# A change to a kernel

A Trainium2 kernel in raw Bass. Each change is traced through the code before it is run; then its result is given, and at the end why.

## The inputs

From the reference program:

~~~python
kernel_name = 'mk_gnn_resnorm_d2_gnn_r8_540b69'
~~~

The reference program's inputs, by name, type and shape:

~~~text
x: float32 [12500, 32]
src: int32 [212500]
dst: int32 [212500]
edge_attr_32: float32 [212500, 32]
edge_attr_4: float32 [212500, 4]
L1_gnn_W1: float32 [32, 64]
L1_gnn_b1: float32 [64]
L1_gnn_W2: float32 [64, 256]
L1_gnn_b2: float32 [256]
L1_gnn_si_w0: float32 [8, 8]
L1_gnn_si_w1: float32 [8, 8]
~~~

## The kernel

This version passes the check below. Parts that the changes do not touch are left out, as marked.

~~~python
import itertools
import math
from contextlib import ExitStack
import concourse.bass as bass
from concourse import mybir
F32 = mybir.dt.float32
BF16 = mybir.dt.bfloat16
F16 = mybir.dt.float16
I32 = mybir.dt.int32
ALU = mybir.AluOpType
ACT = mybir.ActivationFunctionType
AX_X = mybir.AxisListType.X
RMAX = bass.bass_isa.ReduceOp.max
P = 128
TPG = 4
GPC = 4
TPC = TPG * GPC
SPC = 2
TPS = TPC // SPC
SW = 76
# ... lines 21 to 24 left out
CPP = 5
UW = 104
D3 = 96
RANGES = 3
HR = 33
HB = 14
KR = 5
# ... lines 32 to 38 stand in the diff
MUL = 8
HID = 64
WN = 4 * MUL * MUL
M0 = MUL
M1 = 9 * MUL
DM = M1 - M0
ALPHA = 0.25
C110 = 1.0 / 3.0 ** 0.5
SI_SCALE = 1.0 / MUL ** 0.5
EPS = 1e-5
def gnn_program(nc, x_d, src_d, dst_d, first_d, efT_d, sh_d, w1_d, b1_d, w2_d, si_d, out_d):
    n_out = out_d.shape[0]
    NPAD = x_d.shape[0]
    NP = NPAD // P
    CHUNKS = src_d.shape[0]
    TILES = CHUNKS * TPC
    GROUPS = CHUNKS * GPC
    WIDES = -(-(n_out + SW) // WIDE)
    SUMW = WIDES * WIDE
    NC = P
    SKIPS = -(-NP * D // WIDE)
    PAIRS = CHUNKS // 2
    PT = CPP * TPC + UPP * UT
    PATTERNS = -(-TILES // PT)
    U = PATTERNS * UPP
    DT = U * UT
    CG = (TILES - DT) // TPC
    LAST = TILES - UPP * UT
    REGULAR = (PATTERNS - 1) * PT
# ... lines 68 to 74 stand in the diff
    SPLITS = 2
# ... lines 76 to 82 stand in the diff
        return len(DVE_TILES) * (i // UT) + sum(t < i % UT for t in DVE_TILES)
    def act_evicts(i):
        return i - dve_evicts(i)
    def chunk_tile(n):
        return n // CPP * PT + n % CPP * TPC
    def unit_tile(u):
        return (u // UPP * PT + CPP * TPC if u < U - UPP else LAST) + u % UPP * UT
    SRC_LOADS = sum(1 + (unit_tile(n * UPP) % TPC != 0) + ((unit_tile(n * UPP) + UPP * UT) % TPC != 0)
# ... lines 91 to 98 left out
    def turn_of(g):
        tiles = TPC * (last_chunk_of(0, g) + 1)
        unit = max(u for u in range(U) if unit_tile(u) < tiles)
        chunk = max(n for n in range(CG) if chunk_tile(n) < tiles)
        return max(unit + 2, chunk_turn(chunk) + 1)
    groups_at = {turn_of(g): g for g in range(NG[0])}
    assert len(groups_at) == NG[0]
# ... lines 106 to 110 left out
    with ctx:
        def sb(name, shape, dt=F32):
            return ctx.enter_context(nc.sbuf_tensor(name, shape, dt))
        def sem(name):
            return ctx.enter_context(nc.semaphore(name))
        y_d = nc.dram_tensor("scaled_x_table", (NPAD, D), F32).ap()
        x1_d = nc.dram_tensor("x1_table", (NPAD, D), F32).ap()
        x_sb = sb("x_sb", [P, NP, D])
        CW = HR * RANGES * P // 2
# ... lines 120 to 122 left out
        sumT = [sumT_all[0:D3, :], sumT_all[0:DM, :]]
        deg = sb("deg", [P, NP])
        root = sb("root", [P, NP])
        dinv = sb("dinv", [P, NP])
        mean = sb("mean", [P, NP])
        var = sb("var", [P, NP])
        std = sb("std", [P, NP])
        x1T = [t[:, NC * D + TILES:NC * D + TILES + WIDE] for t in room]
        z_row = sb("z_row", [P, GB, D])
        z_sq = sb("z_sq", [P, GB, D])
        dst_i = sb("dst_i", [P, TILES], I32)
        dst_f = room[1][:, NC * D:NC * D + TILES]
        rel_b = sb("rel_b", [P, TILES], BF16)
# ... lines 136 to 140 left out
        prod_all = sb("prod_all", [P, 2, TPG, 6, MUL, MUL])
        prod = [prod_all[:, b] for b in range(2)]
        lane = sb("lane", [P, NC, TPC], BF16)
# ... lines 144 to 150 left out
        lane_i = sb("lane_i", [P, WIDE], I32)
        lane_f = sb("lane_f", [P, WIDE])
# ... lines 153 to 157 left out
        w1 = sb("w1", [P, GPC, HID])
        b1 = sb("b1", [2 * HID, 1])
        w2 = sb("w2", [P, WN])
        w2t = sb("w2t", [P, 4, MUL, MUL])
# ... lines 162 to 168 left out
        sh = [sb(f"sh{k}", [P, TPC, 4]) for k in range(2)]
        efT = [sb(f"efT{k}", [P, TPG * P]) for k in range(2)]
        oh_all = [sb(f"oh{k}", [P, TPC, SW]) for k in range(2)]
        oh = [[o[:] for o in oh_all]] * 2
        stage = sb("stage", [P, NP * D3 // 2])
        hi, lo = (stage[:, v * TILES // 2:(v + 1) * TILES // 2].bitcast(BF16) for v in range(2))
        table = stage[:].bitcast(BF16).rearrange("p (h f) -> p h f", f=D3)
        def staged(at, shape):
# ... lines 177 to 180 left out
            return stage[:, at:at + size].rearrange(f"p ({' '.join(names)}) -> p {' '.join(names)}",
                                                    **dict(zip(names, shape)))
        feat = [staged(k * TPC * 3 * MUL, (TPC, 3, MUL)) for k in range(2)]
        vec = [staged((2 + k) * TPC * 3 * MUL, (TPC, 3, MUL)) for k in range(2)]
        dots = staged(4 * TPC * 3 * MUL, (TPC, MUL, 3))
        msg = [staged(5 * TPC * 3 * MUL + k * TPC * M1, (TPC, M1)) for k in range(2)]
        hT = [sb(f"hT{b}", [P, TPG * P]) for b in range(2)]
        near_lanes = sb("near_lanes", [P, LW], F16)
        low_lanes = sb("low_lanes", [P, 3, 44], F16)
        wide_lane = near_lanes[:].bitcast(F32)[:, 0:WIDE]
        wide_oh = [prod[0].rearrange("p t b i o -> p (t b i o)")[:, 0:2 * WIDE].rearrange("p (t w) -> p t w", t=2)] * 2
        key = sb("key", [P, DT])
# ... lines 193 to 198 stand in the diff
        rows_u = sb("rows_u", [P, D3])
        parts = sb("parts", [P, D])
        ident_b = sb("ident_b", [P, P], BF16)
        flat = prod_all[:].rearrange("p b t c i o -> p (b t c i o)")
        flat1 = prod_all[:, 1].rearrange("p t c i o -> p (t c i o)")
        dsrc = flat[:, 0:DT].bitcast(I32)
        spread = [flat[:, b * LW // 2:(b + 1) * LW // 2].bitcast(BF16) for b in range(KR)]
        ohlow = lane[:].rearrange("p c t -> p (c t)")[:, 0:LR * OHS].rearrange("p (t l) -> p t l", l=OHS)
        assert LR * OHS <= NC * TPC and LR > KR
# ... lines 208 to 212 left out
        blocks = q_sb[:, 0:NP, :]
        picked = flat1[:, 0:HB * D].rearrange("p (h f) -> p h f", f=D)
        part_rows = flat1[:, 512:512 + HBS * D].rearrange("p (j f) -> p j f", f=D)
        ohhigh = flat1[:, 768:768 + NP]
        ohlowT = flat1[:, 896:896 + P // 2].bitcast(BF16)
        ohhi = z_sb[:, 0:64, :].rearrange("p c f -> p (c f)").bitcast(BF16)
        ohlo = q_sb[:, 0:64, :].rearrange("p c f -> p (c f)").bitcast(BF16)
# ... lines 220 to 234 stand in the diff
        ps_pos = ps[:, 7, P:P + U]
        ps_low = ps[:, 7, 0:P]
        ps_piece = [ps[:, 3 + j % 4, 0:HB * D] for j in range(HBS)]
        ps_deg = ps[:, 7, 0:NP]
        ps_count = ps[0:CHUNKS, 6, 0:TPC * TWIN]
        s_in = sem("s_in")
        s_xin = sem("s_xin")
# ... lines 242 to 276 left out
        s_mlane = sem("s_mlane")
        s_shp = sem("s_shp")
# ... lines 279 to 287 left out
        s_dacc = sem("s_dacc")
        s_blank = sem("s_blank")
        s_ohs = sem("s_ohs")
        s_turned = sem("s_turned")
        s_turnedc = sem("s_turnedc")
        s_piece = sem("s_piece")
        s_pick = sem("s_pick")
# ... lines 295 to 300 stand in the diff
        s_woh = [sem(f"s_woh{l}") for l in range(2)]
        s_wmm = [sem(f"s_wmm{l}") for l in range(2)]
        s_wadd = [sem(f"s_wadd{l}") for l in range(2)]
        s_zero = sem("s_zero")
        s_tr = [sem(f"s_tr{l}") for l in range(2)]
        s_ld = [sem(f"s_ld{l}") for l in range(2)]
        s_node = [sem(f"s_node{l}") for l in range(2)]
# ... lines 308 to 320 left out
        s_ft = sem("s_ft")
        s_prod = sem("s_prod")
        s_red = sem("s_red")
        s_msg = sem("s_msg")
# ... lines 325 to 328 left out
        def skip_pieces(q):
            return [(c, min(P, NP * D - c)) for c in range(q * WIDE, min(NP * D, (q + 1) * WIDE), P)]
        block = ctx.enter_context(nc.Block())
        rows_at = {last_chunk_of(1, g) + 3: g for g in range(NG[1] - 1)}
        @block.sync
        def _(sp):
            sp.dma_start(dst_i[:], dst_d).then_inc(s_in, 16)
            sp.dma_start(first_tile_i, dst_d[0:1, :].to_broadcast([P, TILES])).then_inc(s_in, 16)
            sp.dma_start(first_i[:], first_d.to_broadcast([P, GROUPS])).then_inc(s_in, 16)
# ... lines 338 to 361 left out
            for b in range(2):
                sp.dma_start(b1[b * HID:(b + 1) * HID, :], b1_d).then_inc(s_win, 16)
# ... lines 364 to 384 left out
            def load_edges(n):
                k = n % 2
                if n >= 2:
                    sp.wait_ge(s_msg, 2 * (n - 1))
                sp.dma_start(efT[k][:], efT_d[n]).then_inc(s_edge[k], 16)
                sp.dma_start(sh[k][:], sh_d[n]).then_inc(s_edge[k], 16)
# ... lines 391 to 418 left out
        def _(pool):
            pool.iota(lane_i[:], [[1, WIDE]], base=0, channel_multiplier=0).then_inc(s_pool_c, 1)
            pool.memset(bounds[:, 0:1], 1.0 - TWIN).then_inc(s_bounds, 1)
            pool.memset(bounds[:, 1:2], 1.0 - SW).then_inc(s_bounds, 1)
# ... lines 423 to 445 left out
            pool.memset(node_at, float(2 * WIDE)).then_inc(s_member, 1)
            pool.wait_ge(s_member, 1)
            for b in range(2):
                pool.memset(hT[b][HID:P, :], 0.0).then_inc(s_hT1, 1)
                pool.wait_ge(s_hT1, 2 * b + 1)
                pool.memset(hT[b][HID:HID + 1, :], 1.0).then_inc(s_hT1, 1)
# ... lines 452 to 454 left out
            def gather(layer, k, i, rows, table):
                loads = SPC if layer == 0 else 1
                pool.wait_ge(s_idx[layer][k], 16 * loads * i + 16 * loads)
                if not isinstance(i, int) or i:
                    if layer == 0:
                        pool.wait_ge(s_sum[0], 2 * i + k - 1)
# ... lines 461 to 465 left out
                else:
                    pool.wait_ge(s_sum[0], CG)
                    pool.wait_ge(s_table[1], 16 * NG[0])
                pool.sem_inc(s_begun[layer], 1)
# ... lines 470 to 483 left out
        def _(act):
            def clear_sums(layer):
                act.activation(sumT[layer], zero_b[0:sumT[layer].shape[0], 0:1].to_broadcast([sumT[layer].shape[0], SUMW]),
                               ACT.Copy).then_inc(s_zero, 1)
# ... lines 488 to 503 left out
            act.activation(table[:, :, 0:D], blocks, ACT.Copy).then_inc(s_high_part, 1)
            def middle_part():
                act.wait_ge(s_rest, 1)
                act.activation(table[:, :, D:2 * D], blocks, ACT.Copy).then_inc(s_mid_part, 1)
            def evict(u, t):
# ... lines 509 to 515 left out
                act.activation(counts[u % 2][:, :, t * TWIN:(t + 1) * TWIN].rearrange("p (r h) w -> p r h w", r=RANGES),
                               ps_ring[i % 2].rearrange("p r (h w) -> p r h w", w=TWIN),
                               ACT.Copy).then_inc(s_evict, 1)
            def take_rows(u):
# ... lines 520 to 523 left out
                act.activation(rows_u[:], ps_dense, ACT.Copy).then_inc(s_dsb, 1)
            def deviations(layer, g):
                cut = slice(starts[layer][g], starts[layer][g + 1])
# ... lines 527 to 546 left out
            for q in range(SKIPS):
                parts_of = skip_pieces(q)
                act.wait_ge(s_xt, q + 1)
                act.activation(x1T[q % 2][0:parts_of[-1][1], 0:P * len(parts_of)], ps_xt[0:parts_of[-1][1], 0:P * len(parts_of)],
                               ACT.Copy).then_inc(s_xtc, 1)
# ... lines 552 to 554 left out
                a, b = parts_of[0][0], sum(parts_of[-1])
                act.activation(x_flat[:, a:b], ps_si[:, 0:b - a], ACT.Copy).then_inc(s_sic, 1)
            def rectify(g):
# ... lines 558 to 564 left out
                act.activation(hT[b][0:HID, :], ps_h[b], ACT.Relu, bias=b1[b * HID:(b + 1) * HID, :]).then_inc(s_relu, 1)
            def scalars(n):
                k = n % 2
                act.wait_ge(s_g[1][k], 16 * TPC * (n // 2 + 1))
                if n >= 2:
                    act.wait_ge(s_prod, 2 * GPC * (n - 1))
                act.activation(feat[k][:, :, 0::2, :], xg[k][:, :, 0:MUL].unsqueeze(2).to_broadcast([P, TPC, 2, MUL]),
                               ACT.Copy).then_inc(s_scal, 1)
                act.activation(vec[k][:].rearrange("p t m i -> p t i m"),
                               xg[k][:, :, MUL:D].rearrange("p t (i m) -> p t i m", m=3), ACT.Copy).then_inc(s_scal, 1)
# ... lines 575 to 583 stand in the diff
            for n in range(CHUNKS):
                rectify(GPC * n)
                rectify(GPC * n + 1)
                scalars(n)
                if n + 1 < CHUNKS:
# ... lines 589 to 594 stand in the diff
        @block.tensor
        def _(pe):
            ohhi_v = ohhi[:, 0:NP * TPC].rearrange("p (c t) -> p c t", t=TPC)
            ohlo_v = ohlo[:, 0:NC * TPC].rearrange("p (c t) -> p c t", t=TPC)
            ohhi_w = ohhi[:, 2048:2048 + NP * TPC].rearrange("p (c t) -> p c t", t=TPC)
            ohlo_w = ohlo[:, 2048:2048 + NC * TPC].rearrange("p (c t) -> p c t", t=TPC)
            pe.wait_ge(s_pool_c, 15)
            for n in range(CHUNKS):
                if n % 4 == 0:
                    pe.wait_ge(s_toh, n // 4 + 1)
                mm = pe.matmul(ps_count, ones_at[:, CHUNKS - n:2 * CHUNKS - n],
                               oht[:, n // 4 % 4, n % 4].rearrange("p w t -> p (w t)"),
                               start=(n == 0), stop=(n == CHUNKS - 1))
                if n % 4 == 3:
                    mm.then_inc(s_tmm, 1)
            pe.wait_ge(s_near, 1)
            all_near = pe.value_load(near[0:1, 0:1], min_val=0, max_val=1)
            pe.matmul(ps_deg, zero_b[:], zero_b[:, 0:NP], start=True, stop=False)
            with pe.If(all_near == 1):
                for i in range(TWIN):
                    a, b = ((ohhi_v, ohlo_v), (ohhi_w, ohlo_w))[i % 2]
                    pe.wait_ge(s_ndoh, 3 * i + 10)
                    for t in range(TPC):
                        mm = pe.matmul(ps_deg, b[0:CHUNKS, :, t], a[0:CHUNKS, :, t], start=False, stop=False)
                    mm.then_inc(s_ndmm, 1)
            with pe.Else():
                with pe.Fori(0, PAIRS) as i:
                    for k, (a, b) in enumerate(((ohhi_v, ohlo_v), (ohhi_w, ohlo_w))):
                        pe.wait_ge(s_doh, 4 * i + 2 * k + 6)
                        for t in range(TPC):
                            mm = pe.matmul(ps_deg, b[:, :, t], a[:, :, t], start=False, stop=False)
                        mm.then_inc(s_dmm, 1)
            pe.matmul(ps_deg, zero_b[:], zero_b[:, 0:NP], start=False, stop=True).then_inc(s_degree, 1)
# ... lines 628 to 631 left out
            def wait_sums_bank():
                if chunks_in[0]:
                    pe.wait_ge(s_acc[0], SPC * chunks_in[0])
# ... lines 635 to 638 left out
            def window_sums(layer, rows, n):
                k = n % 2
                if layer == 0:
                    pe.wait_ge(s_g[0][k], 16 * TPC * (n // 2 + 1))
                else:
                    pe.wait_ge(s_msg, 2 * n + 2)
                pe.wait_ge(s_oh[layer], n + 1)
                if layer == 0:
                    wait_sums_bank()
                    chunks_in[0] += 1
                elif n >= 1:
                    pe.wait_ge(s_acc[1], SPC * n)
                for t in range(TPC):
                    mm = pe.matmul(ps_sum[layer][:, t // TPS, :], rows[:, t, :], oh[layer][k][:, t, :],
                                   start=(t % TPS == 0), stop=(t % TPS == TPS - 1))
                mm.then_inc(s_sum[layer], 1)
            def wide_sums(layer, rows, n, landed):
                HALVES = TPC // 2
                with pe.Fori(0, WIDES) as v:
                    if layer == 0:
                        pe.wait_ge(*landed)
                    else:
                        pe.wait_ge(s_msg, 2 * n + 2)
                    for m in range(HALVES):
                        pe.wait_ge(s_woh[layer], n * (WIDES * HALVES) + v * HALVES + m + 1)
                        for t in range(2):
                            mm = pe.matmul(ps_wide[layer], rows[:, 2 * m + t, :], wide_oh[layer][:, t, :],
                                           start=(m == 0 and t == 0), stop=(m == HALVES - 1 and t == 1))
                        mm.then_inc(s_wmm[layer], 1)
                pe.wait_ge(s_wmm[layer], (n + 1) * (WIDES * HALVES) + 1)
                pe.sem_inc(s_sum[layer], 1)
            def sums_to_rows(layer, g, gathered, dense):
                pe.wait_ge(s_acc[layer], SPC * gathered)
# ... lines 672 to 676 left out
                for b in range(sizes[layer][g]):
                    col = (starts[layer][g] + b) * P
                    mm = pe.matmul(ps_rows[layer][:, b * D:(b + 1) * D], sumT[layer][:, col:col + P],
                                   parts[0:D3, :] if layer == 0 else places[0:DM, :], start=True, stop=True)
                mm.then_inc(s_tr[layer], 1)
            def count_tile(i):
# ... lines 683 to 688 left out
                for r in range(RANGES):
                    mm = pe.matmul(ps_ring[i % 2][:, r, :], ohlow[:, i % LR, 0:P], spread[i % KR][:, r * RW:(r + 1) * RW],
                                   start=True, stop=True)
                mm.then_inc(s_count, 1)
            def apply_counts(u, share):
# ... lines 694 to 702 left out
                for h in range(NP * share // SHARES, NP * (share + 1) // SHARES):
                    mm = pe.matmul(ps_dense, counts[u % 2][:, h, :], table[:, h, :], start=(h == 0), stop=(h == NP - 1))
                if share == SHARES - 1:
                    mm.then_inc(s_apply, 1)
# ... lines 707 to 712 left out
            def turn(u):
                for t in range(UT):
# ... lines 715 to 720 left out
                    if t == 7:
                        for n in chunks_of(u):
                            window_sums(0, xg[n % 2], n)
                    if 1 <= u <= U and t >= 1:
                        apply_counts(u - 1, t - 1)
            def pick_rows(tile):
# ... lines 727 to 729 left out
                for j in range(HBS):
                    if j >= 4:
                        pe.wait_ge(s_pick, tile * (2 * HBS) + 2 * (j - 4) + 1)
                    for v in range(3):
                        mm = pe.matmul(ps_piece[j], ohlowT, table[:, j * HB:(j + 1) * HB, v * D:(v + 1) * D],
                                       start=(v == 0), stop=(v == 2))
                    mm.then_inc(s_piece, 1)
# ... lines 737 to 740 left out
            with pe.Else():
                pe.wait_ge(s_key, 7)
                pe.wait_ge(s_pos, 1)
                for b in range(7):
                    for c in range(WIDE // P):
                        mm = pe.matmul(ps[:, b, c * P:(c + 1) * P], zero_b[:], zero_b[:], start=True, stop=True)
                mm.then_inc(s_blank, 1)
                pe.wait_ge(s_blank, 1)
                pe.sem_inc(s_apply, U)
                pe.sem_inc(s_placed, U)
                pe.sem_inc(s_count, DT)
# ... lines 752 to 767 left out
            for q in range(SKIPS):
                if q >= 1:
                    pe.wait_ge(s_xtc, q)
                for b, (c, w) in enumerate(skip_pieces(q)):
                    mm = pe.transpose(ps_xt[0:w, b * P:(b + 1) * P], x_flat[:, c:c + w], ident[:])
                mm.then_inc(s_xt, 1)
# ... lines 774 to 776 left out
                for b, (c, w) in enumerate(skip_pieces(q)):
                    mm = pe.matmul(ps_si[:, b * P:b * P + w], x1T[q % 2][0:w, b * P:(b + 1) * P], si[0:w, 0:w],
                                   start=True, stop=True)
                mm.then_inc(s_si, 1)
            pe.wait_ge(s_sic, SKIPS)
            def hidden_pair(g, k, j, edges, first):
                if j == 0:
                    pe.wait_ge(s_edge[k], edges)
                if not first:
# ... lines 786 to 808 stand in the diff
                        if done is not None:
                            pe.wait_ge(s_ld[1], done + 1)
# ... lines 811 to 818 stand in the diff
                for k in range(2):
                    chunk(k, k, 32, k, lambda m: wide_sums(1, message_rows(m), m, None))
# ... lines 821 to 827 stand in the diff
        @block.vector
        def _(dve):
            steps = [0]
            def step(ins):
                steps[0] += 1
                ins.then_inc(s_dve_c, 1)
                dve.wait_ge(s_dve_c, steps[0])
            dve.wait_ge(s_in, 64)
            dve.tensor_tensor(rel_tile, dst_i[:], first_tile_i, ALU.subtract).then_inc(s_rel, 1)
            first_of = first_i[:].rearrange("p (m q) -> p m q", q=GPC // SPC)[:, :, 0:1]
            dve.tensor_tensor(rel_b[:].rearrange("p (m t) -> p m t", t=TPS), dst_i[:].rearrange("p (m t) -> p m t", t=TPS),
                              first_of.to_broadcast([P, CHUNKS * SPC, TPS]), ALU.subtract).then_inc(s_rel, 1)
            dve.wait_ge(s_pool_c, 1)
            step(dve.tensor_copy(lane_f[:], lane_i[:]))
            step(dve.tensor_copy(lane[:], lane_f[:, 0:NC].unsqueeze(2).to_broadcast([P, NC, TPC])))
            dve.wait_ge(s_rel, 2)
            def tile_one_hots(i):
                if i >= 4:
                    dve.wait_ge(s_tmm, i - 3)
                dve.tensor_tensor(oht[:, i % 4],
                                  rel_tile[:, 4 * TPC * i:4 * TPC * (i + 1)].rearrange("p (n t) -> p n t", t=TPC).unsqueeze(
                                      2).to_broadcast([P, 4, TWIN, TPC]),
                                  lane[:, 0:TWIN, :].unsqueeze(1).to_broadcast([P, 4, TWIN, TPC]),
                                  ALU.is_equal).then_inc(s_toh, 1)
            for i in range(4):
                tile_one_hots(i)
            dve.tensor_copy(near_lanes[:, 0:WIDE], lane_f[:]).then_inc(s_dve_c, 1)
            dve.tensor_scalar(near_lanes[:, WIDE:2 * WIDE], lane_f[:], float(WIDE), None, ALU.add).then_inc(s_dve_c, 1)
            dve.tensor_scalar(near_lanes[:, 2 * WIDE:LW], lane_f[:, 0:LW - 2 * WIDE], 2.0 * WIDE, None,
                              ALU.add).then_inc(s_dve_c, 1)
            dve.tensor_copy(low_lanes[:, :, 0:43], lane_f[:, 0:P + 1].rearrange("p (a b) -> p a b", b=43)).then_inc(s_dve_c, 1)
            steps[0] += 4
            slope = z_row[:].rearrange("p g f -> p (g f)")[:, 0:CHUNKS]
            rise = z_sq[:].rearrange("p g f -> p (g f)")[:, 0:SPC * CHUNKS]
            step(dve.tensor_scalar(slope, lane_f[:, 0:CHUNKS], -RISE, None, ALU.mult))
            step(dve.tensor_tensor(rise.rearrange("p (n v) -> p n v", v=SPC), first_of.rearrange("p (n v) o -> p n (v o)", v=SPC),
                                   slope.unsqueeze(2).to_broadcast([P, CHUNKS, SPC]), ALU.add))
# ... lines 865 to 875 left out
            step(dve.tensor_tensor(near_f[:, 3:4], near_f[:, 3:4], near_f[:, 4:5], ALU.mult))
            dve.wait_ge(s_member, 1)
            dve.wait_ge(s_din, 64)
            dve.tensor_tensor(tile_at, tile_at_i, tile_at_i[:, 0:1].to_broadcast([U, UT]), ALU.subtract).then_inc(s_tile_at, 1)
            dve.wait_ge(s_tile_at, 1)
            dve.tensor_tensor(node_at[:, 0:UT * TWIN].rearrange("u (t w) -> u t w", w=TWIN),
                              tile_at.unsqueeze(2).to_broadcast([U, UT, TWIN]),
                              lane_f[0:U, 0:TWIN].unsqueeze(1).to_broadcast([U, UT, TWIN]), ALU.add).then_inc(s_tile_at, 1)
# ... lines 884 to 886 left out
            step(dve.tensor_tensor(near_f[:, 2:3], near_f[:, 2:3], near_f[:, 3:4], ALU.mult))
# ... lines 888 to 894 left out
            def degree_one_hots(i, k, n):
                cols = slice(n * TPC, n * TPC + TPC) if isinstance(n, int) else bass.ds(n * TPC, TPC)
                for v, m, oht in ((hi, NP, ohhi), (lo, NC, ohlo)):
                    dve.tensor_tensor(halves(oht, k)[:, 0:m, :], v[:, cols].unsqueeze(1).to_broadcast([P, m, TPC]),
                                      lane[:, 0:m, :], ALU.is_equal).then_inc(s_doh, 1)
            with dve.If(all_near == 1):
# ... lines 901 to 917 left out
                for i in range(TWIN):
# ... lines 919 to 922 left out
                    dve.tensor_tensor(ahi[:, 0:NP, :], hi2[:, cut].unsqueeze(1).to_broadcast([CHUNKS, NP, TPC]),
                                      lane[0:CHUNKS, 0:NP, :], ALU.is_equal).then_inc(s_ndoh, 1)
                    dve.tensor_tensor(alo, lo2[:, cut].unsqueeze(1).to_broadcast([CHUNKS, NC, TPC]),
                                      lane[0:CHUNKS, 0:NC, :], ALU.is_equal).then_inc(s_ndoh, 1)
                    dve.wait_ge(s_ndoh, 3 * i + 8)
                    dve.tensor_tensor(ahi[:, 0:NP, :], ahi[:, 0:NP, :],
                                      count2[:, cut].unsqueeze(1).to_broadcast([CHUNKS, NP, TPC]),
                                      ALU.mult).then_inc(s_ndoh, 1)
# ... lines 931 to 952 left out
            step(dve.tensor_tensor(dinv[:], deg[:], mean[:], ALU.mult))
            dve.wait_ge(s_xin, 16)
            for q in range(SPLITS):
                c = slice(q * SC, (q + 1) * SC)
                dve.tensor_tensor(blocks[:, c, :], x_sb[:, c, :],
                                  dinv[:, c].unsqueeze(2).to_broadcast([P, SC, D]), ALU.mult).then_inc(s_scaled, 1)
            dve.memset(var[:], 1.0).then_inc(s_key, 1)
            dve.wait_ge(s_src, 16 * SRC_LOADS)
            dve.tensor_scalar(low[:].bitcast(I32), dsrc, P - 1, None, ALU.bitwise_and).then_inc(s_key, 1)
            dve.tensor_scalar(key[:].bitcast(I32), dsrc, 7, None, ALU.logical_shift_right).then_inc(s_key, 1)
            dve.wait_ge(s_key, 2)
            dve.tensor_copy(low[:], low[:].bitcast(I32)).then_inc(s_key, 1)
            dve.wait_ge(s_key, 3)
            dve.tensor_copy(high, key[:].bitcast(I32)).then_inc(s_key, 1)
            dve.wait_ge(s_key, 5)
            for to, of, offset in zip(counted_places(key), counted_places(high), counted_tiles(rel_tile)):
                dve.scalar_tensor_tensor(out=to, in0=of, scalar=float(TWIN), in1=offset, op0=ALU.mult,
# ... lines 970 to 975 left out
            dve.tensor_scalar(w2[:], w2[:], ALPHA, None, ALU.mult).then_inc(s_w2x, 1)
            dve.wait_ge(s_w2x, 2)
            dve.tensor_scalar(w2[:, 128:192], w2[:, 128:192], C110, None, ALU.mult).then_inc(s_w2x, 1)
            dve.scalar_tensor_tensor(out=si[:], in0=si[:], scalar=SI_SCALE, in1=ident[:], op0=ALU.mult,
                                     op1=ALU.add).then_inc(s_w2x, 1)
            dve.wait_ge(s_w2x, 4)
            w2v = w2[:].rearrange("p (c i o) -> p c i o", c=4, i=MUL)
            dve.tensor_copy(w2t[:, 0:2].rearrange("p c o i -> p c i o"), w2v[:, 1:3]).then_inc(s_w2x, 1)
            dve.tensor_copy(w2t[:, 2:4].rearrange("p c o i -> p c i o"), w2v[:, 0:4:3]).then_inc(s_w2x, 1)
            def tiles(t, first, count):
                if isinstance(first, int):
                    return t[:, first:first + count]
                return t[:, bass.ds(first, count)]
            def one_hots(layer, n):
# ... lines 990 to 999 stand in the diff
            def load_bases(tile):
                at = tile // TPG
                _, found = nc.values_load_multi_w_load_instructions(
                    first_i[0:1, at:at + GPC], engines=[mybir.EngineType.DVE], min_val=0, max_val=n_out,
                    skip_runtime_bounds_check_because="the first edges of spans point to nodes 0 to n_out, the padding's")
                return found[::GPC // SPC]
            def add_sums(layer, n, bases):
                dve.wait_ge(s_sum[layer], n + 1)
                for v in range(SPC):
                    if n or v:
                        dve.wait_ge(s_acc[layer], SPC * n + v)
                    at = bass.ds(bases[v], SW)
                    dve.tensor_tensor(sumT[layer][:, at], sumT[layer][:, at], ps_sum[layer][:, v, :],
                                      ALU.add).then_inc(s_acc[layer], 1)
            def add_wide_sums(layer, n, reduced=None, of=None):
                HALVES = TPC // 2
                dsts, first = (dst_f, n * TPC) if of is None else of
# ... lines 1017 to 1020 left out
                dve.tensor_copy(wide_lane, lane_f[:]).then_inc(s_wadd[layer], 1)
                with dve.Fori(0, WIDES) as v:
                    dve.wait_ge(s_wadd[layer], chain + 2 * v + 1)
                    for m in range(HALVES):
                        made = n * (WIDES * HALVES) + v * HALVES + m
                        dve.wait_ge(s_wmm[layer], made + 1)
                        dve.tensor_tensor(wide_oh[layer], tiles(dsts, first + 2 * m, 2).unsqueeze(2).to_broadcast([P, 2, WIDE]),
                                          wide_lane.unsqueeze(1).to_broadcast([P, 2, WIDE]),
                                          ALU.is_equal).then_inc(s_woh[layer], 1)
                    dve.wait_ge(s_woh[layer], made + 1)
                    dve.tensor_scalar(wide_lane, wide_lane, float(WIDE), None,
                                      ALU.add).then_inc(s_wadd[layer], 1)
                    dve.wait_ge(s_wmm[layer], made + 2)
                    at = bass.ds(v * WIDE, WIDE)
                    dve.tensor_tensor(sumT_all[0:(D, DM)[layer], at], sumT_all[0:(D, DM)[layer], at], ps_wide[layer], ALU.add).then_inc(s_wadd[layer], 1)
                dve.wait_ge(s_wadd[layer], chain + 2 * WIDES + 1)
                dve.sem_inc(s_acc[layer], SPC)
# ... lines 1038 to 1042 left out
            def spread_over(layer, t, g):
                return t[:, starts[layer][g]:starts[layer][g + 1]].unsqueeze(2).to_broadcast([P, sizes[layer][g], D])
            def fetch_rows(layer, g, z):
                dve.wait_ge(s_tr[layer], g + 1)
                rows = ps_rows[layer][:, 0:sizes[layer][g] * D].rearrange("p (h f) -> p h f", f=D)
                if layer == 0:
                    dve.tensor_tensor(z, rows, spread_over(0, dinv, g), ALU.mult).then_inc(s_ld[0], 1)
# ... lines 1050 to 1054 left out
            def centre(layer, g, z):
                cols = slice(starts[layer][g], starts[layer][g + 1])
                squares = z_sq[:, 0:sizes[layer][g], :]
# ... lines 1058 to 1060 left out
                dve.wait_ge(s_node[layer], link(layer, dve.scalar_tensor_tensor(
                    out=z, in0=spread_over(layer, mean, g), scalar=-1.0 / D, in1=z, op0=ALU.mult, op1=ALU.add)))
                dve.wait_ge(s_node[layer], link(layer, dve.tensor_tensor(squares, z, z, ALU.mult)))
                return dve.tensor_reduce(var[:, cols], squares, AX_X, ALU.add)
            def scale(layer, g, z, made):
                cols = slice(starts[layer][g], starts[layer][g + 1])
# ... lines 1067 to 1069 left out
                dve.tensor_tensor(blocks_of(layer, to, g), z, spread_over(layer, root, g), ALU.mult).then_inc(s_row[layer], 1)
            def normalise(layer, buffer):
# ... lines 1072 to 1077 left out
                dve.sem_inc(s_last[layer], 1)
# ... lines 1079 to 1088 left out
            def spread_tile(i):
                if i >= KR:
                    dve.wait_ge(s_count, i - KR + 1)
                dve.tensor_scalar(ohlow[:, i % LR, 0:P + 1], low_lanes[:, :, 0:43], low[:, i:i + 1], None,
                                  ALU.is_equal).then_inc(s_ohlow, 1)
                dve.tensor_scalar(spread[i % KR], near_lanes[:], key[:, i:i + 1], None, ALU.is_equal).then_inc(s_spread, 1)
# ... lines 1095 to 1112 left out
            def place_of(u):
                if u >= 1:
                    dve.wait_ge(s_placed, u)
                dve.tensor_scalar(place_u[:], lane_f[:, 0:UW], pos[:, u:u + 1], None, ALU.is_equal).then_inc(s_place, 1)
            def add_unit(u):
# ... lines 1118 to 1121 left out
                at = bass.ds(bases[u % 4], UW)
                dve.tensor_tensor(sumT_all[0:D3, at], sumT_all[0:D3, at], ps_unit, ALU.add).then_inc(s_dacc, 1)
                dense_adds[0] += 1
            def add_gathered(n, bases):
                dve.wait_ge(s_sum[0], n + 1)
                for v in range(SPC):
                    wait_adds()
                    at = bass.ds(bases[v], SW)
# ... lines 1130 to 1134 left out
            def add_picked_rows(m, t):
                tile = m * TPC + t
                dve.wait_ge(s_xrow, tile + 1)
                dve.tensor_tensor(ohlow[:, 0, 0:P], low[:, bass.ds(tile, 1)].to_broadcast([P, P]), lane_f[:, 0:P],
                                  ALU.is_equal).then_inc(s_ohs, 1)
                dve.tensor_tensor(ohhigh, high[:, bass.ds(tile, 1)].to_broadcast([P, NP]), lane_f[:, 0:NP],
                                  ALU.is_equal).then_inc(s_ohs, 1)
# ... lines 1142 to 1144 left out
                for j in range(HBS):
# ... lines 1146 to 1148 left out
                    dve.tensor_tensor(picked, ps_piece[j].rearrange("p (h f) -> p h f", f=D),
                                      ohhigh[:, j * HB:(j + 1) * HB].unsqueeze(2).to_broadcast([P, HB, D]),
                                      ALU.mult).then_inc(s_pick, 1)
# ... lines 1152 to 1157 left out
            for layer in range(2):
                dve.sem_inc(s_wmm[layer], 1)
            dve.wait_ge(s_key, 7)
            dve.wait_ge(s_pos, 1)
            with dve.If(all_near == 1):
                for u in range(U + 2):
                    for t in range(UT):
# ... lines 1165 to 1172 left out
                        if u == 0 and t == 4:
                            one_hots(0, 0)
                            one_hots(0, 1)
# ... lines 1176 to 1180 left out
                        if t == 1 and u >= 1:
                            for n in chunks_of(u - 1):
                                add_gathered(n, load_bases(chunk_tile(n)))
                        if t == 4 and u >= 1:
                            for n in chunks_of(u - 1):
                                if n + 2 < CG:
                                    one_hots(0, n + 2)
# ... lines 1188 to 1198 left out
            with dve.Else():
# ... lines 1200 to 1203 left out
                dve.sem_inc(s_xrow, 1)
                dve.wait_ge(s_zero, 1)
                dve.sem_inc(s_var[0], NG[0] - 1)
# ... lines 1207 to 1216 left out
                for n in range(CG // CPP * CPP, CG):
                    add_wide_sums(0, n, of=(dst_f, chunk_tile(n)))
                with dve.Fori(0, DT // TPC) as m:
                    with dve.Fori(0, TPC) as t:
                        add_picked_rows(m, t)
                    add_wide_sums(0, m + CG, of=(dst_c, m * TPC))
                dve.sem_inc(s_dacc, U)
# ... lines 1224 to 1231 stand in the diff
                if not first:
# ... lines 1233 to 1258 stand in the diff
            def reduce_products(n, k, j):
                g = GPC * n + j
                dve.wait_ge(s_prod, 2 * g + 2)
                dve.tensor_reduce(
                    msg[k][:, TPG * j:TPG * (j + 1), 0:6 * MUL],
                    prod[j % 2].rearrange("p t c o i -> p t (c o) i"),
                    AX_X, ALU.add).then_inc(s_red, 1)
# ... lines 1266 to 1280 stand in the diff
                if at >= 2:
                    dve.wait_ge(s_sum[1], n - 1)
# ... lines 1283 to 1289 stand in the diff
                        add_wide_sums(1, n - 1, GPC * n + 1)
                    if done is not None and j == 2:
                        fetch_rows(1, done, blocks_of(1, z_sb, done))
                    if near_sums and j == 3 and at >= 1 and done is None:
                        add_sums(1, n - 1, bases)
                reduce_products(n, k, GPC - 1)
                messages(n, k)
                if done is not None:
                    add_sums(1, n - 1, bases)
            with dve.If(all_near == 1):
                for n in range(CHUNKS):
                    edge_chunk(n, n % 2, 16 * TPC * (n // 2 + 1), n, True, rows_at.get(n))
                    if n in rows_at:
                        centre(1, rows_at[n], blocks_of(1, z_sb, rows_at[n])).then_inc(s_var[1], 1)
                    if n - 2 in rows_at:
                        scale(1, rows_at[n - 2], blocks_of(1, z_sb, rows_at[n - 2]), rows_at[n - 2] + 1)
                add_sums(1, CHUNKS - 1, load_bases(TPC * (CHUNKS - 1)))
                fetch_rows(1, NG[1] - 1, blocks_of(1, z_sb, NG[1] - 1))
# ... lines 1308 to 1313 stand in the diff
                with dve.Fori(1, PAIRS) as i:
                    for k in range(2):
                        edge_chunk(2 * i + k, k, 16 * TPC * i + 16 * TPC, 2, False)
                add_wide_sums(1, CHUNKS - 1, GPC * CHUNKS)
                normalise(1, z_sb)
def kernel(**inputs):
# ... lines 1320 to 1323 left out
    ef, sh = np.asarray(inputs["edge_attr_32"]), np.asarray(inputs["edge_attr_4"])
# ... lines 1325 to 1337 left out
    w1_g = np.zeros((P, GPC, HID), w1.dtype)
    for g in range(GPC):
        w1_g[D * g:D * (g + 1), g, :] = w1
    w2_p = np.zeros((P, WN), w2.dtype)
    for to, of in enumerate((0, 1, 3, 2)):
        w2_p[0:HID, 64 * to:64 * to + 64] = w2[:, 64 * of:64 * of + 64]
        w2_p[HID, 64 * to:64 * to + 64] = b2[64 * of:64 * of + 64]
    si_p = np.zeros((P, P), si0.dtype)
    for g in range(P // D):
        si_p[D * g:D * g + MUL, D * g:D * g + MUL] = si0
        for m in range(3):
            si_p[D * g + MUL + m:D * (g + 1):3, D * g + MUL + m:D * (g + 1):3] = si1
    arrays = {
# ... lines 1351 to 1353 left out
        "first": np.ascontiguousarray(dst_p[::TPG * P].reshape(1, -1)),
        "efT": np.ascontiguousarray(padded(ef, ep).reshape(chunks, GPC, TPG * P, D).transpose(0, 1, 3, 2)
                                    .reshape(chunks, GPC * D, TPG * P)),
        "sh": np.ascontiguousarray(padded(sh, ep).reshape(chunks, TPC, P, 4).transpose(0, 2, 1, 3)),
# ... lines 1358 to 1369 left out
~~~

## The check

Each version is built for the chip and then run in the instruction-level simulator with its race detector on. The run must end, and the outputs must be finite and agree with the reference within bounds. A version can fail by a data race, a semaphore race, a deadlock, NaN or inf, wrong values, a read of memory that it has not written, or a refusal by the build. The simulator fills memory that was never written with NaN and refuses most reads of bytes that still belong to an earlier tile. The race detector takes semaphore waits and drains, with what follows from them, as order. Queue order serves between TensorE's matmuls and transposes, except in the row-tile case below; on another engine it does not order a compute instruction's write after an earlier compute instruction's read, whatever the distance. It also counts as data races, when nothing orders them, two engines on one PSUM bank and 32-partition quadrant, reads included; two matmuls from different row tiles of one tiling mode into one bank and quadrant; and two Pool instructions in which different Q7 cores both read or both write the same 16 partitions, the cores being counted from each operand's start partition. A wait on an engine's compute instruction covers its earlier compute instructions. Most reads of SBUF or PSUM bytes last written under another tensor's name are refused, padding included.

## Change 1, to the kernel above

~~~diff
--- before.py
+++ after.py
@@ -32,7 +32,8 @@
 OHS = P + 2
 LR = 15
 GB = 14
-LAST_GROUPS = (8, 6)
+LAST_GROUPS = (14,)
+MB = 14
 SLACK = 40
 WIDE = 512
 D = 32
@@ -68,7 +69,7 @@
     RW = HR * TWIN
     LW = -(-RANGES * RW // 4) * 4
     RISE = n_out / CHUNKS
-    sizes = (GB,) * (NP // GB), (GB,) * ((NP - sum(LAST_GROUPS)) // GB) + LAST_GROUPS
+    sizes = (GB,) * (NP // GB), (MB,) * ((NP - sum(LAST_GROUPS)) // MB) + LAST_GROUPS
     starts = [tuple(itertools.accumulate(s, initial=0)) for s in sizes]
     NG = [len(s) for s in sizes]
     HBS = NP // HB
@@ -76,7 +77,7 @@
     SC = NP // SPLITS
     SHARES = UT - 1
     assert CHUNKS % 2 == 0 and CHUNKS >= 8 and n_out + UW <= SUMW and NP % SPLITS == 0
-    assert NP % HB == 0 and (RANGES - 1) * HR < NP <= RANGES * HR and RW <= WIDE and CHUNKS % 4 == 0 and max(sizes[1]) == GB
+    assert NP % HB == 0 and (RANGES - 1) * HR < NP <= RANGES * HR and RW <= WIDE and CHUNKS % 4 == 0 and max(sizes[1]) == MB <= GB
     assert starts[0][-1] == starts[1][-1] == NP
     assert CG * TPC + DT == TILES and CG % 2 == 1 and UT * TWIN <= P and DT % TPC == 0 and NP * TWIN <= 2048
     def dve_evicts(i):
@@ -193,6 +194,7 @@
         low = sb("low", [P, DT])
         dst_c = key
         high = oh_all[0][:].rearrange("p t w -> p (t w)")[:, 0:DT]
+        near_oh = [t[:, 0:SW * TPC // 2].bitcast(BF16).rearrange("p (w t) -> p w t", t=TPC) for t in (key, low)]
         unit_first = sb("unit_first", [1, U], I32)
         pos = sb("pos", [P, U])
         place_u = sb("place_u", [P, UW])
@@ -220,15 +222,13 @@
         oht = z_sb[:, 64:128, :].rearrange("p c f -> p (c f)").bitcast(BF16)[:, 0:16 * TPC * TWIN].rearrange(
             "p (b n w t) -> p b n w t", b=4, w=TWIN, t=TPC)
         ps = ctx.enter_context(nc.psum_tensor("ps", [P, 8, 512], F32))
-        ps_w = [ps[:, 2 * b:2 * b + 2, :].rearrange("p a (t n) -> p (a t) n", t=2) for b in range(2)]
-        ps_h = [ps[b * HID:(b + 1) * HID, 4, :] for b in range(2)]
-        ps_h2 = ps[:, 4, :]
+        ps_w = [ps[:, 2 * b:2 * b + 2, :].rearrange("p a (t n) -> p (a t) n", t=2) for b in range(3)]
+        ps_h = [ps[b * HID:(b + 1) * HID, 6, :] for b in range(2)]
+        ps_h2 = ps[:, 6, :]
         ps_xt, ps_si = ps[:, 4, :], ps[:, 0, :]
-        ps_mlane = [ps[:, 5 + 2 * b, 0:SW] for b in range(2)]
-        ps_sh = [ps[:, 5 + 2 * b, 128:128 + 4 * TPC].rearrange("p (t m) -> p t m", m=4) for b in range(2)]
-        ps_sum = [ps[0:m, 7 - l, 0:SPC * SW].rearrange("p (s w) -> p s w", s=SPC) for l, m in enumerate((D, DM))]
-        ps_rows = [ps[:, 7 - l, 0:GB * D] for l in range(2)]
-        ps_wide = [ps[0:m, 7 - l, :] for l, m in enumerate((D, DM))]
+        ps_sum = [ps[0:m, 7, 0:SPC * SW].rearrange("p (s w) -> p s w", s=SPC) for m in (D, DM)]
+        ps_rows = [ps[:, 7, 0:b * D] for b in (GB, MB)]
+        ps_wide = [ps[0:m, b, :] for b, m in ((7, D), (5, DM))]
         ps_ring = [ps[:, RANGES * b:RANGES * (b + 1), 0:RW] for b in range(2)]
         ps_dense = ps[:, 6, 0:D3]
         ps_unit = ps[0:D3, 7, 0:UW]
@@ -295,6 +295,7 @@
         s_xrow = sem("s_xrow")
         s_edge = [sem(f"s_edge{k}") for k in range(2)]
         s_g = [[sem(f"s_g{l}_{k}") for k in range(2)] for l in range(2)]
+        s_near_oh = sem("s_near_oh")
         s_oh = [sem(f"s_oh{l}") for l in range(2)]
         s_sum = [sem(f"s_sum{l}") for l in range(2)]
         s_acc = [sem(f"s_acc{l}") for l in range(2)]
@@ -575,9 +576,12 @@
             def harmonics(n):
                 k = n % 2
                 act.wait_ge(s_edge[k], 32 * (n // 2) + 32)
+                act.sem_inc(s_shp, 1)
+            def widen_one_hots(n):
+                act.wait_ge(s_near_oh, n + 1)
                 if n >= 2:
-                    act.wait_ge(s_msg, 2 * (n - 1))
-                act.activation(ps_sh[k], sh[k][:], ACT.Copy).then_inc(s_shp, 1)
+                    act.wait_ge(s_sum[1], n - 1)
+                act.activation(oh[1][n % 2], near_oh[n % 2].rearrange("p w t -> p t w"), ACT.Copy).then_inc(s_oh[1], 1)
             act.wait_ge(s_mlane, 2)
             harmonics(0)
             late = {n + 1: g for n, g in rows_at.items()}
@@ -589,6 +593,7 @@
                     harmonics(n + 1)
                 rectify(GPC * n + 2)
                 rectify(GPC * n + 3)
+                widen_one_hots(n)
                 if n in late:
                     deviations(1, late[n])
             all_deviations(1)
@@ -786,23 +791,23 @@
                     pe.wait_ge(s_relu, g)
                 pe.matmul(ps_h2, w1[:, j:j + 2, :].rearrange("p g h -> p (g h)"), efT[k][:],
                           start=True, stop=True).then_inc(s_h, 2)
-            def weights(g, j, first):
+            def weights(g, j, first, banks):
                 pe.wait_ge(s_relu, g + 1)
                 if not first:
-                    pe.wait_ge(s_prod, 2 * (g - 1))
+                    pe.wait_ge(s_prod, 2 * (g + 1 - banks))
                 for t in range(TPG):
-                    mm = pe.matmul(ps_w[j % 2][:, t, :], hT[j % 2][:, t * P:(t + 1) * P],
+                    mm = pe.matmul(ps_w[(j if banks == 2 else g) % banks][:, t, :], hT[j % 2][:, t * P:(t + 1) * P],
                                    w2t[:].rearrange("p c o i -> p (c o i)"), start=True, stop=True)
                 mm.then_inc(s_w, 1)
             def message_rows(n):
                 return msg[n % 2][:, :, M0:M1]
-            def chunk(n, k, edges, at, sums, done=None):
+            def chunk(n, k, edges, at, sums, done=None, banks=2):
                 g = GPC * n
                 for j in range(GPC):
                     if j % 2 == 0:
                         hidden_pair(g + j, k, j, edges, at == 0 and j == 0)
                     if not (at == 0 and j == 0):
-                        weights(g + j - 1, (j - 1) % 2, at == 0 and j < 3)
+                        weights(g + j - 1, (j - 1) % 2, at == 0 and j < banks + 1, banks)
                     if done is not None and j == 0:
                         sums_to_rows(1, done, n - 1, 0)
                     if j == (2 if done is None else 3) and at >= 1:
@@ -811,8 +816,8 @@
                         sums(n - 1)
             with pe.If(all_near == 1):
                 for n in range(CHUNKS):
-                    chunk(n, n % 2, 32 * (n // 2) + 32, n, lambda m: window_sums(1, message_rows(m), m), rows_at.get(n))
-                weights(GPC * CHUNKS - 1, 1, False)
+                    chunk(n, n % 2, 32 * (n // 2) + 32, n, lambda m: window_sums(1, message_rows(m), m), rows_at.get(n), 3)
+                weights(GPC * CHUNKS - 1, 1, False, 3)
                 window_sums(1, message_rows(CHUNKS - 1), CHUNKS - 1)
                 sums_to_rows(1, NG[1] - 1, CHUNKS, 0)
             with pe.Else():
@@ -821,7 +826,7 @@
                 with pe.Fori(1, PAIRS) as i:
                     for k in range(2):
                         chunk(2 * i + k, k, 32 * i + 32, 2, lambda m: wide_sums(1, msg[1 - k][:, :, M0:M1], m, None))
-                weights(GPC * CHUNKS - 1, 1, False)
+                weights(GPC * CHUNKS - 1, 1, False, 2)
                 wide_sums(1, message_rows(CHUNKS - 1), CHUNKS - 1, None)
                 for g in range(NG[1]):
                     sums_to_rows(1, g, CHUNKS, 0)
@@ -990,10 +995,8 @@
                 k = n % 2
                 if n >= 2:
                     dve.wait_ge(s_sum[layer], n - 1)
-                a = chunk_tile(n) if layer == 0 else n * TPC
-                spans_of = near_lanes[:, 0:SW] if layer == 0 else ps_mlane[k]
-                if layer == 1:
-                    dve.wait_ge(s_shp, n + 1)
+                a = chunk_tile(n)
+                spans_of = near_lanes[:, 0:SW]
                 dve.tensor_tensor(oh[layer][k], rel_b[:, a:a + TPC].unsqueeze(2).to_broadcast([P, TPC, SW]),
                                   spans_of.unsqueeze(1).to_broadcast([P, TPC, SW]),
                                   ALU.is_equal).then_inc(s_oh[layer], 1)
@@ -1224,8 +1227,14 @@
                 normalise(0, z_sb)
             dve.wait_ge(s_zero, 2)
             for b in range(2):
-                dve.tensor_copy(ps_mlane[b], lane_f[:, 0:SW]).then_inc(s_mlane, 1)
+                part = slice(b * SW // 2, (b + 1) * SW // 2)
+                dve.tensor_copy(lane[:, part, :], lane_f[:, part].unsqueeze(2).to_broadcast([P, SW // 2, TPC])).then_inc(s_mlane, 1)
             dve.wait_ge(s_mlane, 2)
+            def near_one_hots(n):
+                if n >= 2:
+                    dve.wait_ge(s_oh[1], n - 1)
+                dve.tensor_tensor(near_oh[n % 2], rel_b[:, n * TPC:(n + 1) * TPC].unsqueeze(1).to_broadcast([P, SW, TPC]),
+                                  lane[:, 0:SW, :], ALU.is_equal).then_inc(s_near_oh, 1)
             def features(n, k, landed, first):
                 dve.wait_ge(s_g[1][k], landed)
                 dve.wait_ge(s_shp, n + 1)
@@ -1233,26 +1242,26 @@
                     dve.wait_ge(s_prod, 2 * GPC * n)
                     dve.wait_ge(s_ft, 2 * n)
                 dve.tensor_tensor(dots[:], xg[k][:, :, MUL:D].rearrange("p t (i m) -> p t i m", m=3),
-                                  ps_sh[k][:, :, 1:4].unsqueeze(2).to_broadcast([P, TPC, MUL, 3]),
+                                  sh[k][:, :, 1:4].unsqueeze(2).to_broadcast([P, TPC, MUL, 3]),
                                   ALU.mult).then_inc(s_ft, 1)
                 dve.wait_ge(s_ft, 2 * n + 1)
                 dve.tensor_reduce(feat[k][:, :, 1, :], dots[:], AX_X, ALU.add).then_inc(s_ft, 1)
-            def products(n, k, j, first):
+            def products(n, k, j, first, banks):
                 g = GPC * n + j
-                b = j % 2
+                b, bank = j % 2, (j if banks == 2 else g) % banks
                 dve.wait_ge(s_w, g + 1)
                 if not first:
                     dve.wait_ge(s_red, g - 1)
                 cut = slice(TPG * j, TPG * (j + 1))
                 dve.tensor_tensor(
                     prod[b][:, :, 0:3],
-                    ps_w[b][:, :, 0:3 * MUL * MUL].rearrange("p t (c o i) -> p t c o i", c=3, o=MUL),
+                    ps_w[bank][:, :, 0:3 * MUL * MUL].rearrange("p t (c o i) -> p t c o i", c=3, o=MUL),
                     feat[k][:, cut].unsqueeze(3)
                     .to_broadcast([P, TPG, 3, MUL, MUL]),
                     ALU.mult).then_inc(s_prod, 1)
                 dve.tensor_tensor(
                     prod[b][:, :, 3:6],
-                    ps_w[b][:, :, 3 * MUL * MUL:].rearrange("p t (o i) -> p t o i", o=MUL).unsqueeze(2)
+                    ps_w[bank][:, :, 3 * MUL * MUL:].rearrange("p t (o i) -> p t o i", o=MUL).unsqueeze(2)
                     .to_broadcast([P, TPG, 3, MUL, MUL]),
                     vec[k][:, cut].unsqueeze(3).to_broadcast([P, TPG, 3, MUL, MUL]),
                     ALU.mult).then_inc(s_prod, 1)
@@ -1266,15 +1275,15 @@
             def messages(n, k):
                 dve.wait_ge(s_red, GPC * n + GPC)
                 dve.tensor_tensor(msg[k][:, :, 2 * MUL:6 * MUL], msg[k][:, :, 2 * MUL:6 * MUL],
-                                  ps_sh[k][:, :, 0:1].to_broadcast([P, TPC, 4 * MUL]), ALU.mult).then_inc(s_msg, 1)
+                                  sh[k][:, :, 0:1].to_broadcast([P, TPC, 4 * MUL]), ALU.mult).then_inc(s_msg, 1)
                 dve.tensor_tensor(msg[k][:, :, 6 * MUL:M1].rearrange("p t (m o) -> p t m o", m=3),
                                   msg[k][:, :, 0:MUL].unsqueeze(2).to_broadcast([P, TPC, 3, MUL]),
-                                  ps_sh[k][:, :, 1:4].unsqueeze(3).to_broadcast([P, TPC, 3, MUL]),
+                                  sh[k][:, :, 1:4].unsqueeze(3).to_broadcast([P, TPC, 3, MUL]),
                                   ALU.mult).then_inc(s_msg, 1)
             def edge_chunk(n, k, landed, at, near_sums, done=None):
                 first = at == 0
                 if near_sums:
-                    one_hots(1, n)
+                    near_one_hots(n)
                 features(n, k, landed, first)
                 dve.wait_ge(s_ft, 2 * n + 2)
                 dve.wait_ge(s_scal, 2 * n + 2)
@@ -1283,7 +1292,7 @@
                 if near_sums and at >= 1:
                     bases = load_bases(TPC * (n - 1))
                 for j in range(GPC):
-                    products(n, k, j, first and j < 2)
+                    products(n, k, j, first and j < 2, 3 if near_sums else 2)
                     if j >= 1:
                         reduce_products(n, k, j - 1)
                     if not near_sums and j == 1 and at >= 1:
@@ -1308,6 +1317,7 @@
                 centre(1, NG[1] - 1, blocks_of(1, z_sb, NG[1] - 1)).then_inc(s_last[1], 1)
                 scale(1, NG[1] - 1, blocks_of(1, z_sb, NG[1] - 1), NG[1])
             with dve.Else():
+                dve.sem_inc(s_near_oh, CHUNKS)
                 dve.sem_inc(s_var[1], NG[1] - 1)
                 for k in range(2):
                     edge_chunk(k, k, 16 * TPC, k, False)
~~~

### Trace

1. Hunks, in order.
 - Constants and sizes: `LAST_GROUPS` becomes (14,), and `MB` = 14 sets layer-1 group sizes.
 - `near_oh`: bf16 views of `key` and `low`, 608 fp32 columns each.
 - PSUM: `ps_w` takes banks 0-1, 2-3 and 4-5, `ps_h` moves to bank 6, and layer-1 sums and rows move to bank 7. `ps_wide[1]` moves to bank 5. `ps_mlane` and `ps_sh` go.
 - New semaphore `s_near_oh`.
 - ACT: `harmonics` becomes a wait plus `sem_inc`. `widen_one_hots` copies `near_oh` into `oh[1]`.
 - PE: `weights` and `chunk` take `banks`, 3 near and 2 far.
 - DVE: `one_hots` serves layer 0 only, `lane` is refilled, `near_one_hots` is new, `sh` is read directly, and `products` takes `banks`. The far branch adds `sem_inc(s_near_oh, CHUNKS)`.

2. Sizes. The old layer-1 groups were 14, ..., 8, 6. The new ones are all 14, and the old tail also summed to 14, so `starts[1][-1] == NP` still holds. `max(sizes[1]) == MB <= GB` holds, so `z_sq` is large enough. Could a scale be lost from `if n - 2 in rows_at`? The last key of `rows_at` comes from the group before the last. That group now ends 14 blocks before NP instead of 6, so its chunk is no later than before. The scheduled scale stays inside the loop.

3. Does `near_oh` fit? It needs 76*16/2 = 608 fp32 columns, against DT = U*UT. `UT`, `UPP` and `TWIN` stand in left-out lines. Printed limits bound them. `near_lanes` needs LW >= 1024, and `spread` needs 5*LW/2 <= 3072, so TWIN is 11 or 12. `UT*TWIN <= P` together with `t == 7` puts UT between 8 and 11. DT is at most 1216 from `high`. No printed line puts DT below 608, and the exact value cannot be formed. A smaller DT would be a build refusal; this stays a residual doubt.

4. Are `key` and `low` free? Their printed uses are layer-0 work of DVE (`spread_tile`) and the far branch. Before `near_one_hots(0)`, DVE passes `s_zero`, `s_mlane` and the waits on its own normalise chain. A wait on an engine's compute instruction covers its earlier compute instructions, so its old reads are ordered before the write. The views keep the tensors' names.

5. `lane` refill. Parts are slices 0:38 and 38:76, disjoint, each [P, 38, 16]. `ohlow` is a view of `lane` that PE read in layer 0. DVE has since waited on layer-0 sums and on `s_tr[0]`, which follow those matmuls on PE. `dve.wait_ge(s_mlane, 2)` precedes the first read. `rel_b` along t against lane number along w gives the right one-hot at [w, t].

6. The one-hot ring.
 - n=0: DVE writes `near_oh[0]` and `s_near_oh` becomes 1. ACT waits for 1, writes `oh_all[0]`, and `s_oh[1]` becomes 1.
 - n=2: DVE waits `s_oh[1]` >= 1, so widen(0) has finished reading. ACT waits `s_near_oh` >= 3 and `s_sum[1]` >= 1, so PE has finished with `oh_all[0]`.
 - n=CHUNKS-1: the same, with `s_sum[1]` >= CHUNKS-2.
 Layer-0 readers of `oh_all` precede the DVE work that ACT waits for. The permuted source keeps partitions in dim 0, and its bf16 values 0 and 1 widen exactly.

7. Can ACT's new position deadlock? PE's `window_sums(1, ..., n-1)` in chunk n needs `s_oh[1]` >= n, from widen(n-1). ACT issues that after `rectify(4(n-1)+3)` and before `rectify(4n)`. Widen(n) needs `window_sums(n-2)`, issued by PE in chunk n-1. DVE's `near_one_hots(n)` starts its chunk and needs only widen(n-2). For n=1, `rectify(7)` needs the pair at j=2 and, if it waits for `hT[1]`, weights(5). PE issues both before `window_sums(0)`, and widen(0) came earlier. No cycle forms, and a `done` chunk moves the sums to j=3.

8. `sh` lifetime. DVE now reads the DMA buffer through messages(n). `load_edges(n)` waits `s_msg` >= 2*(n-1), which is messages(n-2) complete; for n=2 that is 2. For arrival, ACT waits `s_edge[k]` >= 32*(n//2)+32, the full count of both DMAs, then increments `s_shp`, and DVE waits n+1. Load n+2 cannot start before messages(n), so no later increments fill that count. The Trainium skill page on DMA says only the full increment means that the data landed, and this wait takes the full one. `sem_inc` does not vouch for an ACT datapath write here, since there is none.

9. Three weight buffers. With banks=3 the wait is `2*(g-2)`.
 - g=0, 1, 2: first, banks 0-1, 2-3, 4-5, no wait. The condition `j < 4` covers these.
 - g=3: chunk 1, j=0, waits `s_prod` >= 2, so product 0 is done; pair 0 is reused.
 - g=4*CHUNKS-1: waits 2*(g-2), product g-3.
 `products` uses g % 3 with an integer g and waits `s_w` >= g+1. `hT[j % 2]` and `prod[j % 2]` keep their two-deep guards. In the far branch both sides use j % 2 and the wait is the old 2*(g-1); symbolic g never meets the modulus.

10. First use of moved banks. Could bank 6 collide in `hidden_pair(0)`? ACT read `ps_dense` there, and PE passes `wait_ge(s_sic, SKIPS)`, a later ACT instruction. DVE's `ps_piece` reads in the far branch precede the layer-0 sums that PE's row transposes wait for. Bank 4 carried `ps_xt`, closed by the same `s_sic` wait. Bank 5 last held count rings and pieces, read before layer 0 finished. The early weights touch only banks 0-5 and the hidden pair only 6.

11. Bank 7 within layer 1. `window_sums(0)` waits `s_msg` >= 2, after all of DVE's layer-0 row reads. Later it waits `s_acc[1]` >= 2n. `sums_to_rows` waits for the sums to be added, and the next window waits `s_ld[1]` >= done+1. This gives each PE write and DVE read an order. The far branch's `ps_wide[1]` in bank 5 meets weights only in banks 0-3.

12. Far branch on ACT. Widening runs there too. `s_near_oh` gets CHUNKS at once, and `s_sum[1]` rises once per chunk. ACT copies stale bytes into `oh_all`, which `wide_sums` does not read since it uses `wide_oh` in `prod`. `s_near_oh` has one incrementing engine in either branch.

13. The riskiest new access is ACT's write of `oh[1][n % 2]` from `near_oh[n % 2]`. It is closed by `act.wait_ge(s_near_oh, n + 1)` and `act.wait_ge(s_sum[1], n - 1)`, with DVE's `wait_ge(s_oh[1], n - 1)` guarding the source. No fault follows from the printed lines. The unprinted DT, and any unprinted reader of `key` or `lane`, remain as doubt. The forecast is a pass.

Verdict before the run: it passes the check (chance of passing: 83 in 100).

### Result

The version passed the check.

## Why change 1 passed

A near version failed with a data race:

~~~text
PsumBankConflict: PSUM bank conflict (core 0): Activation WRITE(ps) and the earlier DVE READ(ps) both use PSUM bank 7, partitions 0-31, and nothing orders them: the earlier instruction is DVE instruction #2321 and engine Activation is only synchronized with DVE instructions through #2319.
Prior Instruction I-33625 : DVE TensorTensor wait:S[s_shp]>=1 out=[dt.float32@stage_set+1536:[[4704, 128], [1, 384]]] in=[dt.float32@xg0_set+8:[[512, 128], [32, 16], [1, 24]], dt.float32@ps_set+3969:[[4096, 128], [4, 16], [0, 8], [1, 3]]] op=AluOpType.mult  update:S[s_ft]++1
[cut]
~~~

From that version to this one (the hunks that bear on the fault; 2 others are left out):

~~~diff
--- before.py
+++ after.py
@@ -227,5 +227,4 @@
         ps_h2 = ps[:, 6, :]
         ps_xt, ps_si = ps[:, 4, :], ps[:, 0, :]
-        ps_sh = [ps[:, 7, MB * D + 4 * TPC * b:MB * D + 4 * TPC * (b + 1)].rearrange("p (t m) -> p t m", m=4) for b in range(2)]
         ps_sum = [ps[0:m, 7, 0:SPC * SW].rearrange("p (s w) -> p s w", s=SPC) for m in (D, DM)]
         ps_rows = [ps[:, 7, 0:b * D] for b in (GB, MB)]
@@ -578,7 +577,5 @@
                 k = n % 2
                 act.wait_ge(s_edge[k], 32 * (n // 2) + 32)
-                if n >= 2:
-                    act.wait_ge(s_msg, 2 * (n - 1))
-                act.activation(ps_sh[k], sh[k][:], ACT.Copy).then_inc(s_shp, 1)
+                act.sem_inc(s_shp, 1)
             def widen_one_hots(n):
                 act.wait_ge(s_near_oh, n + 1)
@@ -1246,5 +1243,5 @@
                     dve.wait_ge(s_ft, 2 * n)
                 dve.tensor_tensor(dots[:], xg[k][:, :, MUL:D].rearrange("p t (i m) -> p t i m", m=3),
-                                  ps_sh[k][:, :, 1:4].unsqueeze(2).to_broadcast([P, TPC, MUL, 3]),
+                                  sh[k][:, :, 1:4].unsqueeze(2).to_broadcast([P, TPC, MUL, 3]),
                                   ALU.mult).then_inc(s_ft, 1)
                 dve.wait_ge(s_ft, 2 * n + 1)
@@ -1279,8 +1276,8 @@
                 dve.wait_ge(s_red, GPC * n + GPC)
                 dve.tensor_tensor(msg[k][:, :, 2 * MUL:6 * MUL], msg[k][:, :, 2 * MUL:6 * MUL],
-                                  ps_sh[k][:, :, 0:1].to_broadcast([P, TPC, 4 * MUL]), ALU.mult).then_inc(s_msg, 1)
+                                  sh[k][:, :, 0:1].to_broadcast([P, TPC, 4 * MUL]), ALU.mult).then_inc(s_msg, 1)
                 dve.tensor_tensor(msg[k][:, :, 6 * MUL:M1].rearrange("p t (m o) -> p t m o", m=3),
                                   msg[k][:, :, 0:MUL].unsqueeze(2).to_broadcast([P, TPC, 3, MUL]),
-                                  ps_sh[k][:, :, 1:4].unsqueeze(3).to_broadcast([P, TPC, 3, MUL]),
+                                  sh[k][:, :, 1:4].unsqueeze(3).to_broadcast([P, TPC, 3, MUL]),
                                   ALU.mult).then_inc(s_msg, 1)
             def edge_chunk(n, k, landed, at, near_sums, done=None):
~~~

The weak place is bank 7. In the near version both `ps_sh` buffers lie there, from column `MB * D`. The message's offset puts that column at 384, so `MB` was 12 there, in a hunk that is not printed; with this version's `MB` of 14 it would be 448. The message's read offset 3969 is 7*512 + 384 + 1, which is `ps_sh[0][:, :, 1:4]` in the `dots` instruction of `features(0)`, behind `S[s_shp]>=1`. The printed part of the message does not show the Activation write, but the code singles out `harmonics(1)`: `harmonics` holds the only printed Activation write into bank 7, `harmonics(0)` raises the `s_shp` that the read waits for, and from n = 2 the `s_msg` wait comes after the read. For n = 1 it waits only on `s_edge[1]`, since `s_msg` is waited on from n = 2, so nothing orders it after the read. The columns differ, but the message and the Trainium skill's PSUM page count by bank and 32-partition quadrant. The page measured Scalar and Vector accesses of this kind colliding on trn2.

The kernel before the change placed the buffers in banks `5 + 2 * b`, so writing buffer 1 missed the bank of buffer 0.

This version has no `ps_sh`. `harmonics` issues `act.sem_inc(s_shp, 1)` after the full edge count 32 * (n // 2) + 32, and DVE reads `sh[k]` from SBUF. The buffer is kept by `sp.wait_ge(s_msg, 2 * (n - 1))`, which holds the reload until `messages(n - 2)` is complete. Bank 7 is left in layer 1 to the window sums and row transposes, ordered by `s_sum[1]`, `s_acc[1]`, `s_tr[1]` and `s_ld[1]`. A chip run: not run.

The trace in hindsight. The forecast was right. Step 8 decided it: `sh` landed under the full count, DVE waits on `s_shp`, and the reload waits on `s_msg`. Step 11 ordered what stays in bank 7. Step 13 named the one-hot copy as riskiest, while the near version failed at the bank shared by `ps_sh`, which step 1 only lists as removed. Step 3's width of `key` and `low` against 608 columns rested on unprinted DT; the pass settles that they are wide enough. Steps 4, 7 and 10 leaned on partly left-out code (the normalise chain, `rectify`, layer 0), and the pass reports no race or deadlock there for the branch that ran. Which branch the inputs took is not printed, so the other is not run as far as shown.

To carry over. When a change packs double buffers or accumulators into fewer PSUM banks, list each pair of engines that may touch the same bank and quadrant, even in disjoint columns, and find the wait for each. If a buffer is instead read straight from the DMA's SBUF tile, check that the reload waits for the last of the new readers.
